# A change to a kernel

A Trainium2 kernel in raw Bass for eight cores. Each change is traced through the code before it is run; then its result is given, and at the end why.

## The inputs

From the reference program:

~~~python
kernel_name = 'mk_prb_d1_jaxref_2048_1445ce'
def setup_inputs(seed: int = 0):
    np.random.seed(seed)
    _w = jnp.asarray
    def _L0_attn_setup():
        import jax, jax.numpy as jnp
        import numpy as np
        EPS = 1e-15
        HEAD_DIM = 32
        PAD_VAL = 1.0
        key = jax.random.key(seed)
        k1, k2, k3, k4 = jax.random.split(key, 4)
        B, N, C = (2, 4096, 2048)
        s = 1.0 / np.sqrt(C).astype(np.float32)
        x = jax.random.normal(k1, (B, N, C), jnp.float32)
        w_qkv = jax.random.normal(k2, (3 * C, C), jnp.float32) * s
        w_proj = jax.random.normal(k3, (C, C), jnp.float32) * s
        b_proj = jax.random.normal(k4, (C,), jnp.float32) * 0.01
        return {'x': x, 'w_qkv': w_qkv, 'w_proj': w_proj, 'b_proj': b_proj}
    _L0_attn_in = _L0_attn_setup()
    def _L0_ffn_setup():
        import jax, jax.numpy as jnp
        import numpy as np
        DIM = 2048
        HIDDEN = 8192
        GROUP = 64
        def _ternary_weight(w, group_size):
            wb = w.astype(jnp.bfloat16)
            wg = wb.reshape(-1, group_size)
            scale = jnp.clip(jnp.mean(jnp.abs(wg), axis=-1, keepdims=True), 1e-08, None)
            q = jnp.clip(jnp.round(wg / scale), -1.0, 1.0)
            qs = (q * scale).reshape(w.shape).astype(w.dtype)
            return w + jax.lax.stop_gradient(qs - w)
        def _rms_norm(x):
            eps = jnp.asarray(jnp.finfo(x.dtype).eps, x.dtype)
            ms = jnp.mean(jnp.square(x), axis=-1, keepdims=True)
            return x * jax.lax.rsqrt(ms + eps)
        key = jax.random.key(seed)
        k_x, k_fc, k_proj = jax.random.split(key, 3)
        x = jax.random.normal(k_x, (4, 4096, DIM), dtype=jnp.float32)
        W_fc = jax.random.normal(k_fc, (HIDDEN, DIM), dtype=jnp.float32) / np.sqrt(DIM)
        W_proj = jax.random.normal(k_proj, (DIM, HIDDEN), dtype=jnp.float32) / np.sqrt(HIDDEN)
        return {'x': x, 'W_fc': W_fc, 'W_proj': W_proj}
    _L0_ffn_in = _L0_ffn_setup()
    _d = {
        "L0_attn_x": _L0_attn_in["x"],
        "L0_attn_w_qkv": _L0_attn_in["w_qkv"],
        "L0_attn_w_proj": _L0_attn_in["w_proj"],
        "L0_attn_b_proj": _L0_attn_in["b_proj"],
        "L0_ffn_W_fc": _L0_ffn_in["W_fc"],
        "L0_ffn_W_proj": _L0_ffn_in["W_proj"],
    }
    _x0 = _d["L0_attn_x"]
    _d["L0_attn_x"] = jax.random.normal(jax.random.fold_in(jax.random.key(seed), 1), (4, 2048, 2048), dtype=_x0.dtype)
    del _x0
    return _d
~~~

## The kernel

This version passes the check below. Parts that the changes do not touch are left out, as marked.

~~~python
import numpy as np
import concourse.bass as bass
import concourse.mybir as mybir
from concourse.bass_utils import run_bass_kernel_spmd
F32 = mybir.dt.float32
BF16 = mybir.dt.bfloat16
ALU = mybir.AluOpType
ACT = mybir.ActivationFunctionType
AXX = mybir.AxisListType.X
C = 2048
TOK = 2048
OWN = 1024
HID = 8192
NCH = 8
NUNIT = 16 * NCH
RT = 5
RR = 4
LN_EPS = 1e-5
ATT_EPS = 1e-15
RMS_EPS = float(np.finfo(np.float32).eps)
KV_X = [0, 1, 5, 6, 3, 4, 7]
KV_C = {1: 0, 4: 0, 5: 1, 6: 1}
NPROD = 28
def up_order():
    out = []
    for c in range(NCH):
        if c == 0:
            out += [(0, i, 0) for i in range(4)] + [(0, i, 1) for i in range(4)]
            out += [(0, i, t) for i in range(4, 8) for t in range(2)]
        else:
            out += [(c, i, t) for i in range(8) for t in range(2)]
    return out
UP = up_order()
def kv_tile(tt):
    m, i = divmod(tt, 4)
    n, blk = divmod(m, 2)
    pb, idx = divmod(n, 7)
    return pb, idx, blk, i
NTT = NPROD * 8
CTILES = [tt for tt in range(NTT) if kv_tile(tt)[1] in KV_C]
CIDX = {tt: k for k, tt in enumerate(CTILES)}
def build_program():
    nc = bass.Bass("TRN2", target_bir_lowering=False)
    def din(name, shape, dt=F32):
        return nc.dram_tensor(name, shape, dt, kind="ExternalInput").ap()
    def dint(name, shape, dt):
        return nc.dram_tensor(name, shape, dt, kind="Internal").ap()
    xd = din("xd", [16, 128, C])
    xr = din("xr", [16, 128, OWN])
    w1d = din("w1d", [64, 128, 16 * 128])
# ... lines 51 to 55 left out
    y = nc.dram_tensor("y", [16, 128, OWN], F32, kind="ExternalOutput").ap()
# ... lines 57 to 59 left out
    F0 = K0 + 8192
    def at(name, shape, dt, off):
        return nc.alloc_sbuf_tensor_at(name, [128] + shape, dt, offset=off)
# ... lines 63 to 65 left out
    st = at("st", [2, 24], F32, K0 + 6784)
    mv = at("mv", [2, 2], F32, K0 + 6976)
    sd = at("sd", [2, 1], F32, K0 + 7008)
    rs = at("rs", [2, 1], F32, K0 + 7040)
    nb = at("nb", [2, 1], F32, K0 + 7072)
    ks = at("ks", [16], F32, K0 + 7104)
    xnh = at("xnh", [16, OWN], BF16, F0)
# ... lines 73 to 75 left out
    trn = [at(f"trn{i}", [2048], BF16, F0 + 98304 + 4096 * i) for i in range(RT)]
    raw = [at(f"raw{i}", [2048], BF16, (F0 + 118784 + 4096 * i) if i < 3 else F0 + 200192) for i in range(RR)]
    pos = at("pos", [2048], BF16, F0 + 131072)
    neg = at("neg", [2048], BF16, F0 + 135168)
    s1 = at("s1", [256], F32, F0 + 139264)
    s1t = at("s1t", [256], F32, F0 + 140288)
    sg = at("sg", [32], F32, K0 + 7168)
    sgb = at("sgb", [32], BF16, K0 + 7296)
    sc = at("sc", [256], BF16, F0 + 141312)
    hf = at("hf", [256], BF16, F0 + 141824)
    nh = at("nh", [256], BF16, F0 + 142336)
    rt = [at(f"rt{i}", [512], F32, F0 + 142848 + 2048 * i) for i in range(2)]
    gt = [at(f"gt{i}", [512], F32, F0 + 146944 + 2048 * i) for i in range(2)]
    qt = [at(f"qt{i}", [512], F32, F0 + 151040 + 2048 * i) for i in range(2)]
    stg = [at(f"stg{i}", [512], F32, F0 + 155136 + 2048 * i) for i in range(4)]
    gs = [at(f"gs{i}", [512], F32, F0 + 163328 + 2048 * i) for i in range(2)]
    M0 = F0 + 167424
    xt = [at(f"xt{i}", [C], F32, M0 + 8192 * i) for i in range(2)]
    bnc = at("bnc", [2, 16, 256], BF16, M0 + 16384)
    bgx = [at(f"bgx{i}", [4, 2, 512], BF16, M0 + 8192 * i) for i in range(2)]
    bgf = [at(f"bgf{i}", [512], F32, M0 + 16384 + 2048 * i) for i in range(4)]
    bgo = at("bgo", [4, 2, 512], BF16, M0 + 24576)
    wr = [at(f"wr{i}", [8, 512], F32, F0 + 16384 * i) for i in range(4)]
    xo = [at(f"xo{i}", [8, 2, 512], BF16, F0 + o) for i, o in enumerate((118784, 65536, 81920))]
    wo = [at(f"wo{i}", [2, 8, 512], BF16, M0 + 16384 * i) for i in range(2)]
    u2 = at("u2", [8, 512], F32, F0 + 98304)
    u3 = at("u3", [8, 512], F32, F0 + 142848)
    cc = [at(f"cc{i}", [512], F32, F0 + 114688 + 2048 * i) for i in range(2)]
    kvt = [at(f"kvt{i}", [1056], BF16, F0 + 135168 + 2112 * i) for i in range(3)]
    t2 = at("t2", [2, 512], F32, F0 + 200192)
    bdh = at("bdh", [16, 128], BF16, F0 + 159232)
    bdl = at("bdl", [16, 128], BF16, F0 + 163328)
    wqr = [at(f"wqr{i}", [16, 128], F32, M0 + 16384 * i) for i in range(2)]
    wqo = [at(f"wqo{i}", [2, 16, 128], BF16, M0 + 16384 * i + 8192) for i in range(2)]
    xqh = at("xqh", [16, OWN], BF16, F0)
    xql = at("xql", [16, OWN], BF16, F0 + 32768)
# ... lines 112 to 115 left out
    qh = [at(f"qh{i}", [512], BF16, F0 + 149504 + 1024 * i) for i in range(3)]
    ql = [at(f"ql{i}", [512], BF16, F0 + 152576 + 1024 * i) for i in range(3)]
    rec = at("rec", [512], F32, F0 + 143360)
    att = [at(f"att{i}", [512], F32, F0 + 145408 + 2048 * i) for i in range(2)]
    fa = [at(f"fa{i}", [512], F32, F0 + 2048 * i) for i in range(3)]
    fx = [at(f"fx{i}", [512], F32, F0 + 6144 + 2048 * i) for i in range(3)]
    ft = at("ft", [512], F32, F0 + 12288)
    fo = [at(f"fo{i}", [512], F32, F0 + 14336 + 2048 * i) for i in range(3)]
    pb = [nc.alloc_psum_tensor(f"pb{i}", [128, 512], F32) for i in range(8)]
    def S(name):
        return nc.alloc_semaphore(name)
    s_cst = S("s_cst")
    s_x = [S("s_x0"), S("s_x1")]
    s_mv = S("s_mv")
    s_sd = S("s_sd")
    s_rs = S("s_rs")
    s_nrm = S("s_nrm")
    s_lnt = S("s_lnt")
    s_lnh = S("s_lnh")
    s_lnl = S("s_lnl")
    s_xst = S("s_xst")
    s_pst = S("s_pst")
    s_bgx = [S("s_bgx0"), S("s_bgx1")]
    s_pl = S("s_pl")
    s_bgh = S("s_bgh")
    s_bgl = S("s_bgl")
    s_bgs = S("s_bgs")
    s_raw = [S(f"s_raw{i}") for i in range(RR)]
    s_rf = S("s_rf")
    s_trn = S("s_trn")
# ... lines 146 to 178 left out
    s_nd = S("s_nd")
    s_at = S("s_at")
    s_ah = S("s_ah")
    s_al = S("s_al")
    s_fl = [S(f"s_fl{i}") for i in range(3)]
    s_out = [S(f"s_out{i}") for i in range(3)]
    LNP = {8 + 16 * (i // 4) + 2 * (i % 4): 8 + i for i in range(8)}
    BG = {34 + 5 * b + i: (b, i) for b in range(16) for i in range(5)}
    def is_up(u):
        return u % 16 < 8
    def up_groups(u):
        return [n for n, (c, i, t) in enumerate(UP) if 16 * c + i == u]
    def x_dst(t, q):
        if t < 8:
            return (xnh[:, 4 * q:4 * q + 4, 128 * t:128 * t + 128],
                    xnl[:, 4 * q:4 * q + 4, 128 * t:128 * t + 128])
        b = 128 * (t % 2)
        return (bnc[:, 0, 4 * q:4 * q + 4, b:b + 128],
                bnc[:, 1, 4 * q:4 * q + 4, b:b + 128])
    def b4(p):
        return p[:].rearrange("p (k t) -> p k t", k=4)
    def quarters(u):
        return (16, 128) if is_up(u) else (8, 256)
    with nc.Block() as block:
        @block.sync
        def _(e):
            e.dma_start(out=ct[:].rearrange("p a b -> p (a b)"), in_=cst[:, :]).then_inc(s_cst, 16)
            e.dma_start(out=bp[:], in_=bpd[:, :]).then_inc(s_cst, 16)
            def load_x(t):
                if t >= 2:
                    e.wait_ge(s_lnt, 4 * (t - 1))
                e.dma_start(out=xt[t % 2][:], in_=xd[t, :, :]).then_inc(s_x[t % 2], 16)
            def store_own(half):
                e.wait_ge(s_lnl, 16 * (half + 1))
                for f in range(2):
                    for k, src in enumerate((xnh, xnl)):
                        e.dma_start(out=xop[0, 2 * half + f, :, :, k, :],
                                    in_=src[:, 8 * f:8 * f + 8, 512 * half:512 * half + 512]
                                    ).then_inc(s_xst, 16)
            def store_peer(q):
                e.wait_ge(s_lnl, 4 * (10 + 2 * q))
                half, part = divmod(q, 2)
                for f in range(2):
                    for k in range(2):
                        e.dma_start(out=xop[1, 2 * half + f, :, :, k, 256 * part:256 * part + 256],
                                    in_=bnc[:, k, 8 * f:8 * f + 8, :]).then_inc(s_pst, 16)
# ... lines 225 to 228 left out
            for t in range(8, 16):
                load_x(t)
                if t == 8:
                    store_own(1)
                if t >= 10 and t % 2 == 0:
                    store_peer((t - 10) // 2)
            store_peer(3)
# ... lines 236 to 254 left out
            for m in range(2 * NPROD):
                n, blk = divmod(m, 2)
                if m == 0:
                    e.wait_ge(s_trn, NUNIT)
                elif m == 1:
                    e.wait_ge(s_dn, 32 * NCH)
# ... lines 261 to 275 left out
            def load_f(f):
                o, th = divmod(f, 2)
                if f >= 3:
                    e.wait_ge(s_qe, 32 + f - 2)
                e.dma_start(out=fa[f % 3][:], in_=acc[o, th, :, :]).then_inc(s_fl[f % 3], 16)
                e.dma_start(out=fx[f % 3][:], in_=xr[o, :, 512 * th:512 * th + 512]
                            ).then_inc(s_fl[f % 3], 16)
# ... lines 283 to 291 left out
            for i in range(3):
                e.wait_ge(s_out[i], 16 * len(range(i, 32, 3)))
        @block.gpsimd
        def _(e):
            def load_raw(u):
                if u >= NUNIT:
                    return
                if u >= RR:
                    e.wait_ge(s_rf, u - RR + 1)
                c, i = divmod(u, 16)
                src = w1d[8 * c + i, :, :] if i < 8 else w2d[8 * c + i - 8, :, :]
                e.dma_start(out=raw[u % RR][:], in_=src).then_inc(s_raw[u % RR], 16)
            def add_q(n):
                th = UP[n][2]
                before = [k for k in range(n) if UP[k][2] == th]
                e.wait_ge(s_q, n + 1)
                if before:
                    e.wait_ge(s_qa, before[-1] + 1)
                e.tensor_tensor(gs[th][:], gs[th][:], qt[n % 2][:], ALU.add).then_inc(s_qa, 1)
            def accumulate(k):
                o, th = divmod(k % 32, 2)
                e.wait_ge(s_dne, k + 1)
                if k < 32:
                    e.dma_start(out=acc[o, th, :, :], in_=stg[k % 4][:]).then_inc(s_acc[k % 4], 16)
                else:
                    e.dma_start(out=acc[o, th, :, :], in_=stg[k % 4][:],
                                accum_op=ALU.add).then_inc(s_acc[k % 4], 16)
            def sums(b, i, h):
                src = bgx[b % 2]
                f0, f1, f2, f3 = bgf
                if i < 2:
                    if i == 0 and h == 0:
                        e.wait_ge(s_bgx[b % 2], 16 * (b // 2 + 1))
                        if b:
                            e.wait_ge(s_bgl, b)
                    f, o = ((f0, 0), (f1, 2), (f2, 3), (f3, 1))[2 * i + h]
                    e.tensor_tensor(f[:], src[:, o, 0, :], src[:, o, 1, :], ALU.add).then_inc(s_pl, 1)
                elif i == 2 and h == 0:
                    e.wait_ge(s_pl, 12 * b + 4)
                    e.tensor_tensor(f2[:], f2[:], f1[:], ALU.add).then_inc(s_pl, 1)
                elif i == 2:
                    e.tensor_tensor(f1[:], f0[:], f1[:], ALU.subtract).then_inc(s_pl, 1)
                elif i == 3 and h == 0:
                    e.wait_ge(s_pl, 12 * b + 6)
                    e.tensor_tensor(f0[:], f2[:], f0[:], ALU.subtract).then_inc(s_pl, 1)
                elif i == 3:
                    e.wait_ge(s_pl, 12 * b + 7)
                    e.tensor_tensor(f3[:], f3[:], f0[:], ALU.subtract).then_inc(s_pl, 1)
                else:
                    e.wait_ge(s_bgh, 2 * b + h + 1)
                    for o, f in ((0, f2), (2, f1)) if h == 0 else ((1, f0), (3, f3)):
                        e.tensor_tensor(bgo[:, o, 1, :], f[:], bgo[:, o, 0, :], ALU.subtract).then_inc(s_pl, 1)
                    if h:
                        e.wait_ge(s_pl, 12 * b + 12)
                        e.engine_nop().then_inc(s_bgl, 1)
            def load_w(p, i):
                e.dma_start(out=wr[i][:].rearrange("p k t -> p (k t)"), in_=wkv[p, i, :, :]
                            ).then_inc(s_wr[i], 16)
            for u in range(RR):
                load_raw(u)
            e.memset(gs[0][:], 0.0).then_inc(s_gz, 1)
            e.memset(gs[1][:], 0.0).then_inc(s_gz, 1)
            e.wait_ge(s_gz, 2)
            for u in range(RR, 6):
                load_raw(u)
            for n in range(4):
                add_q(n)
            for u in range(NUNIT):
                load_raw(u + 6)
                if is_up(u):
                    for h, n in enumerate(up_groups(u)):
                        if n >= 4:
                            add_q(n)
                        if u in BG:
                            sums(*BG[u], h)
                else:
                    for k in range(4):
                        accumulate(32 * (u // 16) + 4 * (u % 16 - 8) + k)
                        if u in BG and k < 2:
                            sums(*BG[u], k)
                if 120 <= u < 124:
                    e.wait_ge(s_up, len(UP))
                    load_w(0, (0, 2, 1, 3)[u - 120])
            for p in range(1, 4):
                for i, last in ((1, 3), (2, 4), (0, 5), (3, 6)):
                    e.wait_ge(s_wop, 4 * (7 * (p - 1) + last + 1))
                    load_w(p, i)
            for o in range(32):
                if o < 2:
                    e.wait_ge(s_kvp, 8 * (NPROD - 1 + o))
                else:
                    e.wait_ge(s_wqs, o - 1)
                e.dma_start(out=wqr[o % 2][:].rearrange("p k t -> p (k t)"), in_=wqd[o, :, :]
                            ).then_inc(s_wqr[o % 2], 16)
        @block.tensor
        def _(e):
            e.wait_ge(s_cst, 32)
            def transposes(t, qs=range(4)):
                e.wait_ge(s_nrm, t + 1)
                for q in qs:
                    if 4 * t + q >= 2:
                        e.wait_ge(s_lnl, 4 * t + q - 1)
                    for k in range(4):
                        r = e.transpose(pb[6 + q % 2][:, 128 * k:128 * k + 128],
                                        xt[t % 2][:, 512 * q + 128 * k:512 * q + 128 * k + 128],
                                        ct[:, 1, :])
                    r.then_inc(s_lnt, 1)
            def up(n):
                c, i, th = UP[n]
                u = 16 * c + i
                e.wait_ge(s_trn, u + 1)
                e.wait_ge(s_lnl, 16 * (th + 1))
                if n >= 3:
                    e.wait_ge(s_upe, n - 2)
                w = trn[u % RT][:].rearrange("p (k t) -> p k t", k=16)
                t = slice(512 * th, 512 * th + 512)
                for k in range(16):
                    e.matmul(pb[n % 3][:], w[:, k, :], xnh[:, k, t], start=(k == 0), stop=False)
                    r = e.matmul(pb[n % 3][:], w[:, k, :], xnl[:, k, t], start=False, stop=(k == 15))
                r.then_inc(s_up, 1)
            def down(k):
# ... lines 413 to 415 left out
                e.wait_ge(s_trn, u + 1)
                if k >= 3:
                    e.wait_ge(s_dne, k - 2)
                w = trn[u % RT][:].rearrange("p (k t) -> p k t", k=8)
                t = slice(512 * th, 512 * th + 512)
                for j in range(8):
                    if r32 < 2:
                        e.wait_ge(s_lo, 16 * c + (2 * j + 1 + th if c else 15 + th))
                    lhs = w[:, j, 128 * (o % 2):128 * (o % 2) + 128]
                    e.matmul(pb[3 + k % 3][:], lhs, hh[:, j, t], start=(j == 0), stop=False)
                    r = e.matmul(pb[3 + k % 3][:], lhs, hl[:, j, t], start=False, stop=(j == 7))
                r.then_inc(s_dn, 1)
            transposes(0)
            transposes(1)
            transposes(2)
            transposes(3)
            up(0)
            transposes(4)
            up(1)
            transposes(5)
            up(2)
            transposes(6)
            up(3)
            transposes(7)
            for i in range(4):
                up(4 + i)
            for u in range(4, NUNIT):
                if is_up(u):
                    for n in up_groups(u):
                        up(n)
                else:
                    for k in range(4):
                        down(32 * (u // 16) + 4 * (u % 16 - 8) + k)
                        if k == 1 and u in LNP:
                            transposes(LNP[u], (0, 1))
                        if k == 1 and u - 1 in LNP:
                            transposes(LNP[u - 1], (2, 3))
                if u == 123:
                    e.wait_ge(s_qa, len(UP))
                    for th in range(2):
                        e.matmul(pb[6 + th][:], ct[:, 0, :], gs[th][:], start=True, stop=True
                                 ).then_inc(s_ms, 1)
            def vk(k):
                p, idx, blk, i = kv_tile(CTILES[k])
                ch = KV_C[idx]
                first = blk == 0 and i == 0 and idx in (1, 5)
                last = blk == 1 and i == 3 and idx in (4, 6)
                e.wait_ge(s_kvl, k + 1)
                if first and p:
                    e.wait_ge(s_vke, 4 * p + 1)
                elif first:
                    e.wait_ge(s_msr, 2)
                t = kvt[k % 3]
# ... lines 469 to 496 left out
            def attend(f):
                g, th = divmod(f, 2)
                if f == 0:
                    e.wait_ge(s_dnm, 1)
                e.wait_ge(s_qe, f + 1)
                if f >= 2:
                    e.wait_ge(s_at, f - 1)
                for ps, ah, al in ((pb[3 + f % 2], bdh, bdl), (pb[5 + f % 2], dnh, dnl)):
                    e.matmul(ps[:], ah[:, g, :], qh[f % 3][:], start=True, stop=False)
                    e.matmul(ps[:], al[:, g, :], qh[f % 3][:], start=False, stop=False)
                    r = e.matmul(ps[:], ah[:, g, :], ql[f % 3][:], start=False, stop=True)
                r.then_inc(s_nd, 1)
            e.wait_ge(s_xq, 16 * 8)
            for f in range(64):
# ... lines 511 to 522 left out
                for k in range(16):
                    if f == 32 and k in (3, 8):
                        attend(30 if k == 3 else 31)
                    if f in (32, 33) and k >= 14:
                        e.wait_ge(s_al, f - 3 + 2 * (k - 14))
                    e.matmul(pb[f % 3][:], w[:, 0, k, :], xh[:, k, t], start=(k == 0), stop=False)
                    e.matmul(pb[f % 3][:], w[:, 1, k, :], xh[:, k, t], start=False, stop=False)
                    r = e.matmul(pb[f % 3][:], w[:, 0, k, :], xl[:, k, t], start=False, stop=(k == 15))
                r.then_inc(s_qp, 1)
                if f == 0:
                    while done < len(CTILES):
                        vk(done)
                        done += 1
                if 2 <= f < 32:
                    attend(f - 2)
        @block.vector
        def _(e):
            def stats(t):
                b = t % 2
                e.wait_ge(s_x[b], 16 * (t // 2 + 1))
                for k in range(4):
                    e.bn_stats(st[:, b, 6 * k:6 * k + 6], xt[b][:, 512 * k:512 * k + 512])
                e.drain()
                e.bn_aggr(mv[:, b, :], st[:, b, :]).then_inc(s_mv, 1)
            def scale(t):
                b = t % 2
                e.wait_ge(s_sd, t + 1)
                e.reciprocal(rs[:, b, :], sd[:, b, :])
                e.drain()
                e.tensor_scalar(nb[:, b, :], mv[:, b, 0:1], -1.0, rs[:, b, :], ALU.mult, ALU.mult
                                ).then_inc(s_rs, 1)
            def low(t, qs=range(4)):
                for q in qs:
                    hi, lo = x_dst(t, q)
                    e.wait_ge(s_lnh, 4 * t + q + 1)
                    e.tensor_tensor(lo, b4(pb[6 + q % 2]), hi, ALU.subtract).then_inc(s_lnl, 1)
            def ternary(u, between=None):
                if u >= NUNIT:
                    if between:
                        between()
                    return
                a, n = quarters(u)
                def v(t):
                    return t[:].rearrange("p (k t) -> p k t", k=a)
                def bc(t):
                    return t[:, 0:n].rearrange("p (o t) -> p o t", o=1).broadcast_to([128, a, n])
                m = 64 // a
                w = v(raw[u % RR])
                if u:
                    e.wait_ge(s_trn, u)
                e.wait_ge(s_raw[u % RR], 16 * (u // RR + 1))
                e.tensor_reduce(s1[:, 0:n], raw[u % RR][:].rearrange("p (k t) -> p t k", k=a),
                                AXX, ALU.add, apply_absolute_value=True)
                e.drain()
                e.transpose(s1t[:, 0:n], s1[:, 0:n])
                e.drain()
                e.tensor_reduce(sg[:], s1t[:, 0:n].rearrange("p (g m) -> p g m", m=m), AXX, ALU.add)
                e.drain()
                e.tensor_scalar(sgb[:], sg[:], 1.0 / 64.0, 1e-8, ALU.mult, ALU.max)
                e.drain()
                e.transpose(sc[:, 0:n].rearrange("p (g m) -> p g m", m=m),
                            sgb[:].rearrange("p (g o) -> p g o", o=1).broadcast_to([128, 32, m]))
                e.drain()
                e.tensor_scalar(hf[:, 0:n], sc[:, 0:n], 0.5, None, ALU.mult)
                e.tensor_scalar(nh[:, 0:n], sc[:, 0:n], -0.5, None, ALU.mult)
                e.drain()
                e.tensor_tensor(v(pos), w, bc(hf), ALU.is_gt)
                e.tensor_tensor(v(neg), w, bc(nh), ALU.is_lt).then_inc(s_rf, 1)
                if between:
                    between()
                e.drain()
                e.tensor_tensor(pos[:], pos[:], neg[:], ALU.subtract)
                e.drain()
                if u >= RT:
                    v0 = u - RT
                    if is_up(v0):
                        e.wait_ge(s_up, max(up_groups(v0)) + 1)
                    else:
                        e.wait_ge(s_dn, 32 * (v0 // 16) + 4 * (v0 % 16 - 8) + 4)
                e.tensor_tensor(v(trn[u % RT]), v(pos), bc(sc), ALU.mult).then_inc(s_trn, 1)
            def square_low(n):
                c, i, th = UP[n]
                t = slice(512 * th, 512 * th + 512)
                e.wait_ge(s_hi, n + 1)
                e.tensor_tensor(hl[:, i, t], gt[n % 2][:], hh[:, i, t], ALU.subtract).then_inc(s_lo, 1)
            def prep_add(n, q):
                p, idx = divmod(n, 7)
# ... lines 610 to 615 left out
                if idx == 2:
                    e.tensor_tensor(a[:, s, :], b[:, s, :], a[:, s, :], ALU.subtract)
                    e.drain()
                    if n or q:
                        e.wait_ge(s_wop, 4 * n + q)
                    e.tensor_tensor(t2[:], c[:, s, :], a[:, s, :], ALU.subtract).then_inc(s_wa, 1)
                elif idx == 3:
                    e.tensor_tensor(b[:, s, :], c[:, s, :], b[:, s, :], ALU.subtract).then_inc(s_wa, 1)
                elif idx == 4:
                    e.tensor_tensor(d[:, s, :], d[:, s, :], c[:, s, :], ALU.subtract)
                    e.drain()
                    e.tensor_tensor(d[:, s, :], d[:, s, :], a[:, s, :], ALU.add).then_inc(s_wa, 1)
                else:
                    e.engine_nop().then_inc(s_wa, 1)
            def w_piece(n, q):
                s = slice(2 * q, 2 * q + 2)
                src = {0: wr[0], 1: wr[2], 3: wr[1], 4: wr[2], 5: wr[0], 6: wr[3]}
                return t2[:] if n % 7 == 2 else src[n % 7][:, s, :]
            def prep_low(n, q):
                s = slice(2 * q, 2 * q + 2)
                e.wait_ge(s_wh, 4 * n + q + 1)
                e.tensor_tensor(wo[n % 2][:, 1, s, :], w_piece(n, q), wo[n % 2][:, 0, s, :],
                                ALU.subtract).then_inc(s_wop, 1)
            stats(0)
            scale(0)
            stats(1)
            scale(1)
            low(0)
            stats(2)
            scale(2)
            low(1)
            ternary(0)
            stats(3)
            scale(3)
            low(2)
            low(3)
            ternary(1)
            stats(4)
            scale(4)
            stats(5)
            scale(5)
            ternary(2)
            low(4)
            ternary(3)
            low(5)
            square_low(0)
            stats(6)
            scale(6)
            low(6)
            square_low(1)
            stats(7)
            scale(7)
            low(7)
            square_low(2)
            square_low(3)
            for u in range(NUNIT):
                if u < 4:
                    ns = [4 + u]
                else:
                    ns = up_groups(u) if is_up(u) else []
                if u in LNP:
                    stats(LNP[u])
                    scale(LNP[u])
                if len(ns) == 2:
                    ternary(u + 4, lambda n=ns[0]: square_low(n))
                    square_low(ns[1])
                else:
                    ternary(u + 4)
                    for n in ns:
                        square_low(n)
                if u in LNP:
                    low(LNP[u], (0, 1))
                if u - 1 in LNP:
                    low(LNP[u - 1], (2, 3))
                if u >= 124:
                    prep_add(0, u - 124)
                    prep_low(0, u - 124)
                if u == 125:
                    for th in range(2):
                        e.wait_ge(s_ms, th + 1)
                        e.tensor_scalar(rsr[:, th, :], pb[6 + th][:], 1.0 / HID, None, ALU.mult
                                        ).then_inc(s_msv, 1)
                if u == 127:
# ... lines 699 to 714 left out
            def kv_low(k):
                t, c = kvt[k % 3], cc[k % 2]
                e.wait_ge(s_kvh, k + 1)
                e.scalar_tensor_tensor(t[:, 256:512], c[:, 0:256], 0.0, t[:, 0:256],
                                       ALU.max, ALU.subtract)
                v = t[:, 512:776].rearrange("p (g t) -> p g t", g=2)
                e.tensor_tensor(t[:, 776:1032].rearrange("p (g t) -> p g t", g=2),
                                c[:, 256:512].rearrange("p (g t) -> p g t", g=2), v[:, :, 0:128],
                                ALU.subtract).then_inc(s_kvl, 1)
            def heads_low(p):
                for ch in range(2):
                    for gi in range(2):
                        g, ps = 8 * ch + 2 * p + gi, pb[4 + 2 * ch + gi]
                        e.wait_ge(s_vkh, 4 * p + 2 * ch + gi + 1)
                        for j in range(4):
                            r = slice(32 * j, 32 * j + 32)
                            e.tensor_tensor(bdl[r, g, r], ps[r, r], bdh[r, g, r], ALU.subtract)
                        e.tensor_copy(ks[:, g:g + 1], ps[:, 128:129]).then_inc(s_vke, 1)
            def w_low(o):
                e.wait_ge(s_wqh, o + 1)
                e.tensor_tensor(wqo[o % 2][:, 1, :, :], wqr[o % 2][:], wqo[o % 2][:, 0, :, :],
                                ALU.subtract).then_inc(s_wqs, 1)
            pend = None
            for tt in range(NTT):
# ... lines 739 to 788 left out
            def attend(f):
                e.wait_ge(s_nd, f + 1)
                e.tensor_scalar(rec[:], pb[5 + f % 2][:], ATT_EPS, None, ALU.add)
                e.drain()
                e.reciprocal(rec[:], rec[:])
                e.drain()
                if f >= 2:
                    e.wait_ge(s_ah, f - 1)
                e.tensor_tensor(att[f % 2][:], pb[3 + f % 2][:], rec[:], ALU.mult).then_inc(s_at, 1)
            def att_low(f):
                g, th = divmod(f, 2)
                t = slice(512 * th, 512 * th + 512)
                e.wait_ge(s_ah, f + 1)
                e.tensor_tensor(atl[:, g, t], att[f % 2][:], ath[:, g, t], ALU.subtract).then_inc(s_al, 1)
            w_low(1)
            for f in range(32):
                e.wait_ge(s_qh, f + 1)
                e.scalar_tensor_tensor(ql[f % 3][:], pb[f % 3][:], 0.0, qh[f % 3][:],
                                       ALU.max, ALU.subtract).then_inc(s_qe, 1)
                if f >= 3:
                    att_low(f - 3)
# ... lines 810 to 819 left out
            for f in range(32):
# ... lines 821 to 826 left out
                e.wait_ge(s_qp, 32 + f + 1)
                e.tensor_tensor(ft[:], pb[(32 + f) % 3][:], ft[:], ALU.add)
                e.drain()
                if f >= 3:
                    e.wait_ge(s_out[f % 3], 16 * (f // 3))
                e.scalar_tensor_tensor(fo[f % 3][:], ft[:], bp[:, o:o + 1], fx[f % 3][:],
                                       ALU.add, ALU.add).then_inc(s_qe, 1)
                if th == 1 and 18 + o < 32:
                    w_low(18 + o)
        @block.scalar
        def _(e):
            e.wait_ge(s_cst, 32)
            def normalise(t):
                b = t % 2
                e.wait_ge(s_mv, t + 1)
                e.activation(sd[:, b, :], mv[:, b, 1:2], ACT.Sqrt, bias=bp[:, 16:17]).then_inc(s_sd, 1)
                e.wait_ge(s_rs, t + 1)
                e.activation(xt[b][:], xt[b][:], ACT.Identity, bias=nb[:, b, :], scale=rs[:, b, :]
                             ).then_inc(s_nrm, 1)
            def high(t, qs=range(4)):
                for q in qs:
                    hi, lo = x_dst(t, q)
                    e.wait_ge(s_lnt, 4 * t + q + 1)
                    if t >= 10 and t % 2 == 0 and q == 0:
                        e.wait_ge(s_pst, 64 * ((t - 8) // 2))
                    e.copy(hi, b4(pb[6 + q % 2])).then_inc(s_lnh, 1)
            def square(n):
                c, i, th = UP[n]
                t = slice(512 * th, 512 * th + 512)
                e.wait_ge(s_up, n + 1)
                e.activation(rt[n % 2][:], pb[n % 3][:], ACT.Relu).then_inc(s_upe, 1)
                e.drain()
                if n >= 2:
                    e.wait_ge(s_lo, n - 1)
                e.activation(gt[n % 2][:], rt[n % 2][:], ACT.Square)
                e.activation(hh[:, i, t], rt[n % 2][:], ACT.Square).then_inc(s_hi, 1)
                e.drain()
                if n >= 2:
                    e.wait_ge(s_qa, n - 1)
                e.activation(qt[n % 2][:], gt[n % 2][:], ACT.Square).then_inc(s_q, 1)
            def copy_out(k):
                e.wait_ge(s_dn, k + 1)
                if k >= 4:
                    e.wait_ge(s_acc[k % 4], 16 * (k // 4))
                e.copy(stg[k % 4][:], pb[3 + k % 3][:]).then_inc(s_dne, 1)
            def sums_high(b, h):
                e.wait_ge(s_pl, 12 * b + 6 + 2 * h)
                if b and h == 0:
                    e.wait_ge(s_bgs, 16 * b)
                for o, f in ((0, bgf[2]), (2, bgf[1])) if h == 0 else ((1, bgf[0]), (3, bgf[3])):
                    r = e.copy(bgo[:, o, 0, :], f[:])
                r.then_inc(s_bgh, 1)
            def prep_high(n, q):
                s = slice(2 * q, 2 * q + 2)
                src = {0: wr[0], 1: wr[2], 3: wr[1], 4: wr[2], 5: wr[0], 6: wr[3]}
                piece = t2[:] if n % 7 == 2 else src[n % 7][:, s, :]
                e.wait_ge(s_wa, 4 * n + q + 1)
                if n == 0 and q == 0:
                    e.wait_ge(s_bgs, 16 * 16)
                if n >= 2 and q == 0:
                    e.wait_ge(s_kvp, 8 * (n - 1))
                e.copy(wo[n % 2][:, 0, s, :], piece).then_inc(s_wh, 1)
            normalise(0)
            normalise(1)
            high(0)
            normalise(2)
            high(1)
            normalise(3)
            high(2)
            high(3)
            normalise(4)
            normalise(5)
            square(0)
            high(4)
            square(1)
            high(5)
            normalise(6)
            square(2)
            high(6)
            normalise(7)
            square(3)
            high(7)
            for u in range(NUNIT):
                if u in BG and BG[u][1] >= 3:
                    b, i = BG[u]
                    sums_high(b, i - 3)
                if u < 4:
                    square(4 + u)
                elif is_up(u):
                    for n in up_groups(u):
                        square(n)
                else:
                    if u in LNP:
                        normalise(LNP[u])
                    for k in range(4):
                        copy_out(32 * (u // 16) + 4 * (u % 16 - 8) + k)
                        if k == 1 and u in LNP:
                            high(LNP[u], (0, 1))
                        if k == 1 and u - 1 in LNP:
                            high(LNP[u - 1], (2, 3))
                if u >= 124:
                    prep_high(0, u - 124)
                if u == 126:
                    for th in range(2):
                        e.wait_ge(s_msv, th + 1)
                        e.activation(rsr[:, th, :], rsr[:, th, :], ACT.Sqrt, bias=bp[:, 17:18]
                                     ).then_inc(s_msr, 1)
            def kv_high(k):
                t, c = kvt[k % 3], cc[k % 2]
                e.wait_ge(s_kve, CTILES[k] + 1)
                if k == 0:
                    e.wait_ge(s_vke, 1)
                if k >= 3:
                    e.wait_ge(s_vk, k - 2)
                e.activation(t[:, 0:256], c[:, 0:256], ACT.Relu)
                v = t[:, 512:776].rearrange("p (g t) -> p g t", g=2)
                e.copy(v[:, :, 0:128], c[:, 256:512].rearrange("p (g t) -> p g t", g=2)).then_inc(s_kvh, 1)
            def heads_high(p):
                for ch in range(2):
                    for gi in range(2):
                        g, ps = 8 * ch + 2 * p + gi, pb[4 + 2 * ch + gi]
                        e.wait_ge(s_vk, 32 * (p + 1))
                        for j in range(4):
                            r = slice(32 * j, 32 * j + 32)
                            q = e.copy(bdh[r, g, r], ps[r, r])
                        q.then_inc(s_vkh, 1)
            def w_high(o):
                e.wait_ge(s_wqr[o % 2], 16 * (o // 2 + 1))
                if o >= 2:
                    e.wait_ge(s_qp, 2 * (o - 1))
                e.copy(wqo[o % 2][:, 0, :, :], wqr[o % 2][:]).then_inc(s_wqh, 1)
            for tt in range(NTT):
                p, idx, blk, i = kv_tile(tt)
# ... lines 960 to 968 left out
            def att_high(f):
                g, th = divmod(f, 2)
                t = slice(512 * th, 512 * th + 512)
                e.wait_ge(s_at, f + 1)
                e.copy(ath[:, g, t], att[f % 2][:]).then_inc(s_ah, 1)
            heads_high(3)
            w_high(1)
            for f in range(32):
                e.wait_ge(s_qp, f + 1)
                if f >= 3:
                    e.wait_ge(s_nd, f - 2)
                e.activation(qh[f % 3][:], pb[f % 3][:], ACT.Relu).then_inc(s_qh, 1)
                if f >= 2:
                    att_high(f - 2)
# ... lines 983 to 989 left out
def unlay(yc):
    return yc.reshape(C, OWN).T
def lay_weights(wqkv, wproj, wfc, wdn, bias):
    f = np.float32
    w1 = wfc.reshape(NCH, 128, 8, 128, 16).transpose(0, 2, 3, 4, 1)
# ... lines 995 to 1014 left out
def lay_tokens(x, core):
    b, half = divmod(core, 2)
    own, peer = x[b, half * OWN:(half + 1) * OWN], x[b, (1 - half) * OWN:(2 - half) * OWN]
    both = np.concatenate([own, peer])
    xd = np.ascontiguousarray(both.reshape(16, 128, 128, 16).transpose(0, 1, 3, 2)).reshape(16, 128, C)
    xr = np.ascontiguousarray(own.T).reshape(16, 128, OWN)
    return dict(xd=xd, xr=xr)
# ... lines 1022 to 1036 left out
~~~

## The check

Each version is built for the chip and then run in the instruction-level simulator with its race detector on. The run must end, and the outputs must be finite and agree with the reference within bounds. A version can fail by a data race, a semaphore race, a deadlock, NaN or inf, wrong values, a read of memory that it has not written, or a refusal by the build. The simulator fills memory that was never written with NaN and refuses most reads of bytes that still belong to an earlier tile.

## Change 1, to the kernel above

~~~diff
--- before.py
+++ after.py
@@ -22,14 +22,16 @@
 KV_C = {1: 0, 4: 0, 5: 1, 6: 1}
 NPROD = 28
 def up_order():
-    out = []
+    out = [(0, 0, 0), (0, 1, 0), (0, 0, 1), (0, 1, 1)]
     for c in range(NCH):
-        if c == 0:
-            out += [(0, i, 0) for i in range(4)] + [(0, i, 1) for i in range(4)]
-            out += [(0, i, t) for i in range(4, 8) for t in range(2)]
-        else:
-            out += [(c, i, t) for i in range(8) for t in range(2)]
+        out += [(c, i, t) for i in range(2 if c == 0 else 0, 8) for t in range(2)]
     return out
+def made_in(u):
+    if u < 8:
+        return {2: [3, 4], 3: [5], 4: [6], 5: [7, 8], 6: [9], 7: [10]}[u]
+    if u < 12:
+        return [u + 3]
+    return [15, 16] if u == 12 else [u + 4]
 UP = up_order()
 def kv_tile(tt):
     m, i = divmod(tt, 4)
@@ -91,6 +93,8 @@
     gs = [at(f"gs{i}", [512], F32, F0 + 163328 + 2048 * i) for i in range(2)]
     M0 = F0 + 167424
     xt = [at(f"xt{i}", [C], F32, M0 + 8192 * i) for i in range(2)]
+    xown = [xt[0], xt[1], at("xa0", [C], F32, F0 + 65536), at("xa1", [C], F32, F0 + 73728),
+            at("xb0", [C], F32, M0 + 16384), at("xb1", [C], F32, M0 + 24576), xt[0], xt[1]]
     bnc = at("bnc", [2, 16, 256], BF16, M0 + 16384)
     bgx = [at(f"bgx{i}", [4, 2, 512], BF16, M0 + 8192 * i) for i in range(2)]
     bgf = [at(f"bgf{i}", [512], F32, M0 + 16384 + 2048 * i) for i in range(4)]
@@ -125,7 +129,7 @@
     def S(name):
         return nc.alloc_semaphore(name)
     s_cst = S("s_cst")
-    s_x = [S("s_x0"), S("s_x1")]
+    s_x = [S(f"s_x{i}") for i in range(6)]
     s_mv = S("s_mv")
     s_sd = S("s_sd")
     s_rs = S("s_rs")
@@ -188,6 +192,12 @@
         return u % 16 < 8
     def up_groups(u):
         return [n for n, (c, i, t) in enumerate(UP) if 16 * c + i == u]
+    def x_src(t):
+        if t < 6:
+            return xown[t], s_x[t], 16
+        return xt[t % 2], s_x[t % 2], 16 * ((t - 2) // 2)
+    def ln_bank(t, q):
+        return pb[(6, 7, 3, 4)[q]] if t < 8 else pb[6 + q % 2]
     def x_dst(t, q):
         if t < 8:
             return (xnh[:, 4 * q:4 * q + 4, 128 * t:128 * t + 128],
@@ -205,9 +215,12 @@
             e.dma_start(out=ct[:].rearrange("p a b -> p (a b)"), in_=cst[:, :]).then_inc(s_cst, 16)
             e.dma_start(out=bp[:], in_=bpd[:, :]).then_inc(s_cst, 16)
             def load_x(t):
-                if t >= 2:
+                if 6 <= t < 8:
+                    e.wait_ge(s_lnt, 4 * (t - 5))
+                elif t >= 8:
                     e.wait_ge(s_lnt, 4 * (t - 1))
-                e.dma_start(out=xt[t % 2][:], in_=xd[t, :, :]).then_inc(s_x[t % 2], 16)
+                buf, sem, _ = x_src(t)
+                e.dma_start(out=buf[:], in_=xd[t, :, :]).then_inc(sem, 16)
             def store_own(half):
                 e.wait_ge(s_lnl, 16 * (half + 1))
                 for f in range(2):
@@ -347,21 +360,28 @@
             def load_w(p, i):
                 e.dma_start(out=wr[i][:].rearrange("p k t -> p (k t)"), in_=wkv[p, i, :, :]
                             ).then_inc(s_wr[i], 16)
-            for u in range(RR):
-                load_raw(u)
+            load_raw(0)
             e.memset(gs[0][:], 0.0).then_inc(s_gz, 1)
             e.memset(gs[1][:], 0.0).then_inc(s_gz, 1)
+            e.wait_ge(s_x[1], 16)
+            load_raw(1)
+            e.wait_ge(s_x[3], 16)
+            load_raw(2)
+            load_raw(3)
             e.wait_ge(s_gz, 2)
-            for u in range(RR, 6):
-                load_raw(u)
-            for n in range(4):
-                add_q(n)
-            for u in range(NUNIT):
+            load_raw(4)
+            load_raw(5)
+            add_q(0)
+            add_q(1)
+            load_raw(6)
+            add_q(2)
+            add_q(3)
+            load_raw(7)
+            for u in range(2, NUNIT):
                 load_raw(u + 6)
                 if is_up(u):
                     for h, n in enumerate(up_groups(u)):
-                        if n >= 4:
-                            add_q(n)
+                        add_q(n)
                         if u in BG:
                             sums(*BG[u], h)
                 else:
@@ -389,11 +409,15 @@
             def transposes(t, qs=range(4)):
                 e.wait_ge(s_nrm, t + 1)
                 for q in qs:
-                    if 4 * t + q >= 2:
+                    if 1 <= t < 8:
+                        e.wait_ge(s_lnl, 4 * t + q - 3)
+                    elif t == 8:
+                        e.wait_ge(s_lnl, 29 + q if q < 2 else 31 + q)
+                    elif t > 8:
                         e.wait_ge(s_lnl, 4 * t + q - 1)
                     for k in range(4):
-                        r = e.transpose(pb[6 + q % 2][:, 128 * k:128 * k + 128],
-                                        xt[t % 2][:, 512 * q + 128 * k:512 * q + 128 * k + 128],
+                        r = e.transpose(ln_bank(t, q)[:, 128 * k:128 * k + 128],
+                                        x_src(t)[0][:, 512 * q + 128 * k:512 * q + 128 * k + 128],
                                         ct[:, 1, :])
                     r.then_inc(s_lnt, 1)
             def up(n):
@@ -425,21 +449,16 @@
                     e.matmul(pb[3 + k % 3][:], lhs, hh[:, j, t], start=(j == 0), stop=False)
                     r = e.matmul(pb[3 + k % 3][:], lhs, hl[:, j, t], start=False, stop=(j == 7))
                 r.then_inc(s_dn, 1)
-            transposes(0)
-            transposes(1)
-            transposes(2)
-            transposes(3)
+            for t in range(4):
+                transposes(t)
             up(0)
             transposes(4)
             up(1)
-            transposes(5)
+            for t in range(5, 8):
+                transposes(t)
             up(2)
-            transposes(6)
             up(3)
-            transposes(7)
-            for i in range(4):
-                up(4 + i)
-            for u in range(4, NUNIT):
+            for u in range(2, NUNIT):
                 if is_up(u):
                     for n in up_groups(u):
                         up(n)
@@ -539,9 +558,10 @@
         def _(e):
             def stats(t):
                 b = t % 2
-                e.wait_ge(s_x[b], 16 * (t // 2 + 1))
+                buf, sem, count = x_src(t)
+                e.wait_ge(sem, count)
                 for k in range(4):
-                    e.bn_stats(st[:, b, 6 * k:6 * k + 6], xt[b][:, 512 * k:512 * k + 512])
+                    e.bn_stats(st[:, b, 6 * k:6 * k + 6], buf[:, 512 * k:512 * k + 512])
                 e.drain()
                 e.bn_aggr(mv[:, b, :], st[:, b, :]).then_inc(s_mv, 1)
             def scale(t):
@@ -555,7 +575,7 @@
                 for q in qs:
                     hi, lo = x_dst(t, q)
                     e.wait_ge(s_lnh, 4 * t + q + 1)
-                    e.tensor_tensor(lo, b4(pb[6 + q % 2]), hi, ALU.subtract).then_inc(s_lnl, 1)
+                    e.tensor_tensor(lo, b4(ln_bank(t, q)), hi, ALU.subtract).then_inc(s_lnl, 1)
             def ternary(u, between=None):
                 if u >= NUNIT:
                     if between:
@@ -636,53 +656,54 @@
                 e.wait_ge(s_wh, 4 * n + q + 1)
                 e.tensor_tensor(wo[n % 2][:, 1, s, :], w_piece(n, q), wo[n % 2][:, 0, s, :],
                                 ALU.subtract).then_inc(s_wop, 1)
+            ternary(0)
             stats(0)
             scale(0)
             stats(1)
             scale(1)
+            stats(2)
             low(0)
-            stats(2)
             scale(2)
+            stats(3)
             low(1)
-            ternary(0)
-            stats(3)
             scale(3)
             low(2)
+            stats(4)
+            scale(4)
             low(3)
             ternary(1)
-            stats(4)
-            scale(4)
             stats(5)
+            low(4)
             scale(5)
-            ternary(2)
-            low(4)
-            ternary(3)
-            low(5)
             square_low(0)
             stats(6)
+            low(5)
             scale(6)
-            low(6)
             square_low(1)
             stats(7)
+            low(6)
             scale(7)
             low(7)
+            ternary(2)
             square_low(2)
             square_low(3)
-            for u in range(NUNIT):
-                if u < 4:
-                    ns = [4 + u]
-                else:
-                    ns = up_groups(u) if is_up(u) else []
+            for u in range(2, NUNIT):
+                ns = up_groups(u) if is_up(u) else []
                 if u in LNP:
                     stats(LNP[u])
                     scale(LNP[u])
-                if len(ns) == 2:
-                    ternary(u + 4, lambda n=ns[0]: square_low(n))
+                units = made_in(u)
+                if len(units) == 2 and ns:
+                    ternary(units[0], lambda: square_low(ns[0]))
+                    ternary(units[1], lambda: square_low(ns[1]))
+                elif len(units) == 2:
+                    ternary(units[0])
+                    ternary(units[1])
+                elif ns:
+                    ternary(units[0], lambda: square_low(ns[0]))
                     square_low(ns[1])
                 else:
-                    ternary(u + 4)
-                    for n in ns:
-                        square_low(n)
+                    ternary(units[0])
                 if u in LNP:
                     low(LNP[u], (0, 1))
                 if u - 1 in LNP:
@@ -841,7 +862,8 @@
                 e.wait_ge(s_mv, t + 1)
                 e.activation(sd[:, b, :], mv[:, b, 1:2], ACT.Sqrt, bias=bp[:, 16:17]).then_inc(s_sd, 1)
                 e.wait_ge(s_rs, t + 1)
-                e.activation(xt[b][:], xt[b][:], ACT.Identity, bias=nb[:, b, :], scale=rs[:, b, :]
+                buf = x_src(t)[0]
+                e.activation(buf[:], buf[:], ACT.Identity, bias=nb[:, b, :], scale=rs[:, b, :]
                              ).then_inc(s_nrm, 1)
             def high(t, qs=range(4)):
                 for q in qs:
@@ -849,7 +871,7 @@
                     e.wait_ge(s_lnt, 4 * t + q + 1)
                     if t >= 10 and t % 2 == 0 and q == 0:
                         e.wait_ge(s_pst, 64 * ((t - 8) // 2))
-                    e.copy(hi, b4(pb[6 + q % 2])).then_inc(s_lnh, 1)
+                    e.copy(hi, b4(ln_bank(t, q))).then_inc(s_lnh, 1)
             def square(n):
                 c, i, th = UP[n]
                 t = slice(512 * th, 512 * th + 512)
@@ -893,26 +915,24 @@
             high(1)
             normalise(3)
             high(2)
+            normalise(4)
             high(3)
-            normalise(4)
-            normalise(5)
             square(0)
             high(4)
+            normalise(5)
             square(1)
             high(5)
             normalise(6)
-            square(2)
             high(6)
             normalise(7)
+            high(7)
+            square(2)
             square(3)
-            high(7)
-            for u in range(NUNIT):
+            for u in range(2, NUNIT):
                 if u in BG and BG[u][1] >= 3:
                     b, i = BG[u]
                     sums_high(b, i - 3)
-                if u < 4:
-                    square(4 + u)
-                elif is_up(u):
+                if is_up(u):
                     for n in up_groups(u):
                         square(n)
                 else:
~~~

### Trace

1. Hunks in order.
- `up_order`: chunk 0 begins (0,0,0),(0,1,0),(0,0,1),(0,1,1), then i=2..7 with both halves. New `made_in`.
- `xown`: tiles 2,3 at F0+65536 and F0+73728; tiles 4,5 at M0+16384 and M0+24576; tiles 6,7 back in `xt`.
- `s_x` grows from 2 to 6; new `x_src`; new `ln_bank` (banks 6,7,3,4 for t<8).
- `load_x` waits change.
- GpSimd prologue: `load_raw` order and new waits on `s_x[1]`, `s_x[3]`; loop from u=2.
- `transposes`: waits, banks, source. PE prologue reordered, loop from u=2.
- `stats`, `low`, `normalise`, `high` use the helpers; Vector and Scalar prologues reordered; `ternary` is driven by `made_in`.

2. Indices. For chunk 0 and i>=2, n = 4+2(i-2)+t = 2i+t, so `len(UP)` is 4+12+112 = 128 as before. `up_groups(0)`=[0,2], `up_groups(1)`=[1,3], `up_groups(2)`=[4,5]. Units made: 0,1,2 in the prologue; 3,4 (u=2), 5, 6, 7,8 (u=5), 9, 10, 11, 12, 13, 14, 15,16 (u=12), then u+4. The sequence is gapless, as `e.wait_ge(s_trn, u)` requires. Past 127, `ternary` returns.

3. Do the new x buffers collide? xb0 and xb1 fill M0+16384..M0+32768 = F0+200192, where `raw3` begins: they touch without overlap. They share bytes with `bnc`, first written by `high(8)`, whose transposes follow `transposes(5)` on PE. xa0/xa1 fill F0+65536..81920; the lines placing xnl, hh and hl are left out. If that region is `hh`, the first write is `square(0)`, after `s_up`; `up(0)` waits `s_lnl` 16, so tiles 2 and 3 have been transposed and evacuated. An `hl` there is written later still. Nothing printed shows a conflict.

4. Loads. s_x[0] takes tiles 0,6,8,...: `16 * ((t - 2) // 2)` gives 32 for t=6 and 48 for t=8, which matches; s_x[1] likewise for 7 and 9. Reuse: tile 6 waits `s_lnt` 4 (tile 0 transposed), tile 7 waits 8, tile 8 waits 28 (tile 6). Each load is therefore issued after the previous increment of its semaphore landed. Can GpSimd's `e.wait_ge(s_x[1], 16)` be met by tile 7's increments? Tile 7 needs `s_lnt` 8, which needs tile 1 normalised, which needs its full 16 first. The first 16 belong to tile 1 alone.

5. Banks. For 1<=t<8, `4 * t + q - 3` equals 4(t-1)+q+1, the count after `low(t-1, q)`, the last reader of that bank. For t=8, q=0,1 wait 29 and 30 (tile 7's readers of 6 and 7); q=2,3 wait 33 and 34 (tile 8's q=0,1). For t>8 the formula is the old one. Does `down(0)` write pb[3] while tile 7 is being read there? `up(2)` has th=1 and waits `s_lnl` 32, and precedes every `down` on PE; pb[4] is covered too. The Trainium skill warns that engines meeting in one bank and quadrant collide; these counts keep them apart.

6. Prologue deadlock, Vector against Scalar. `scale(2)` needs the Sqrt in `normalise(2)`, after `high(0)`, which needs only `transposes(0)`. `low(1)`: `high(1)` follows `normalise(2)`, released by `scale(2)`. `scale(4)`: `normalise(4)` follows `high(2)`, fed by `transposes(2)`, which wait for tile 1's lows, already issued. `low(3)`: `high(3)` follows `normalise(4)`. `square(0)` needs `s_trn` 1 and `s_lnl` 16, both given. `low(4)` follows `square(0)`; `scale(5)` follows `high(4)`. `low(5)` needs `square(1)`, hence `up(1)`, hence `s_trn` 2: `ternary(1)` precedes it. `low(6)`, `scale(7)`, `low(7)` match `high(6)`, `normalise(7)`, `high(7)`. Closed.

7. GpSimd in the prologue. load 4 needs `s_rf` 1 and load 5 needs 2 (`ternary(1)`). `add_q(0)` and `add_q(1)` come before `load_raw(6)`, which waits `s_rf` 3 from `ternary(2)`. `square(2)` needs `s_qa` 1, already given, so `square_low(3)` proceeds. `load_raw(7)` needs `ternary(3)` at u=2, whose raw 3 was loaded early; `square(4)` needs `s_qa` 3, from `add_q(2)` ahead of that load.

8. Loop, u=3..7. At u=4, `square(8)` needs `s_qa` 7: `add_q(6)` follows `load_raw(9)`, `s_rf` 6, `ternary(5)` at u=3. At u=5, `ternary(8)` wants raw 8 (loaded after `s_rf` 5) and `s_up` 8, while `square_low(11)` needs `s_qa` 9 for `square(10)`: `add_q(8)` after `load_raw(10)`, `s_rf` 7, `ternary(6)`. At u=7, `square(14)` needs `add_q(12)`, after `load_raw(12)`, `s_rf` 9, `ternary(8)`. All are earlier in Vector order.

9. u=8..12. `stats(8)` and `scale(8)` meet `normalise(8)` after `square(15)`, which needs `s_qa` 14. At u=9, `low(8,(2,3))` sits behind `copy_out(4)`, needing `accumulate(0)` after `load_raw(14)`, `s_rf` 11, `ternary(10)`. At u=12, `ternary(16)` waits `s_dn` 16; `down(15)` needs `copy_out(12)`, hence `accumulate(8)`, after `load_raw(16)`, `s_rf` 13, `ternary(12)` at u=9. From u=13 the lookahead is the old u+4.

10. Small state. `scale(2)` rewrites `nb[:, 0]` after `s_sd` 3, issued by Scalar behind `normalise(0)`; its queue is strict FIFO per the Trainium skill. `stats(2)` rewrites mv[:, 0] after `scale(0)` consumed both `s_sd` and mv. The lambdas over `ns` run at once, so late binding is harmless. `trn[0]` is rewritten by `ternary(5)` after `s_up` 3 = max(0,2)+1. In chunk 0, `down` waits `s_lo` 15/16, where n=14 and 15 are still (7,0) and (7,1).

11. Remaining doubt. The unprinted sync lines probably hold loads 0..7 and `store_own(0)`. Had that store come before `load_x(4)`, its `s_lnl` 16 would need `low(3)`, now behind `stats(4)`. No printed line shows that, so it only lowers confidence.

12. Forecast. The riskiest new access is tiles 2,3 over F0+65536, closed by `up(0)`'s `e.wait_ge(s_lnl, 16 * (th + 1))` ahead of `square(0)`, if the region is `hh` or `hl`; pb[3]/pb[4] are closed by `up(2)`'s wait of 32. The version is expected to pass.

Verdict before the run: it passes the check (chance of passing: 86 in 100).

### Result

The version passed the check. It also gave the right result on a Trainium2 chip.

## Why change 1 passed

A near version deadlocked:

~~~text
DeadlockException: Deadlock detected!
simulate(): machine quiescent with 5 timeline(s) still parked — deadlock:
  Core 0: DVE waits for ACT, ACT waits for DVE.
  Core 0: DVE is stuck at I-21809 (EventSemaphore, just before kernel.py:578): s_lnh (Sem112) is 12 and must be >= 13. ACT I-27404 (TensorCopy, kernel.py:874) would add 1, but comes 3 instructions after I-27401, where ACT is stuck; 51 more instructions would add to it.
[cut]
~~~

From that version to this one:

~~~diff
--- before.py
+++ after.py
@@ -670,6 +670,6 @@
             low(2)
             stats(4)
+            scale(4)
             low(3)
-            scale(4)
             ternary(1)
             stats(5)
~~~

The change moves `normalise(4)` ahead of `high(3)` on Scalar, so Vector must issue `scale(4)` before it waits in `low(3)`. The line that keeps this right is `scale(4)` placed directly after `stats(4)`.

`normalise(4)` does its Sqrt, which raises `s_sd` to 5, then runs `e.wait_ge(s_rs, t + 1)`, a wait for 5. Only `scale(4)` supplies that count. `low(3)` first runs `e.wait_ge(s_lnh, 4 * t + q + 1)`, a wait for 13. Only `high(3)`, queued behind `normalise(4)`, supplies that.

The near version had `low(3)` before `scale(4)`. Its message fits: `s_lnh` is 12, from `high(0)` to `high(2)`, and DVE wants 13. ACT's `I-27404` would add it, three instructions past the stuck `I-27401`. The message names the DVE and ACT cycle. ACT's own wait is cut, but three instructions before the first copy of `high(3)` the code has the wait for `s_rs` to reach 5: after it come the Identity activation, the `s_lnt` wait and that copy. The other parked timelines are likely dependants.

In the kernel before the change, `low(3)` also preceded `scale(4)`, but there Scalar ran `high(3)` before `normalise(4)`. The message shows the deciding rule: ACT's copy cannot run past the instruction where its queue is stuck, so Vector may not wait for that copy ahead of the instruction that would free ACT. The two prologues need not match in every other place. The chip run of this version was right; the near version on a chip is not run.

The trace in hindsight. Step 6 decided it: "`high(3)` follows `normalise(4)`", with `normalise(4)` reachable through tile 1's lows. It walked `scale(4)` before `low(3)`, as the code does, without saying that the swap would deadlock. Step 12 named other accesses as riskiest.

Recounted: `low(3)` wants `s_lnh` 13 to 16, `s_rs` 5 comes from `scale(4)`, `ternary(16)` waits `s_dn` 16, and `square(14)` needs `s_qa` 13, given by `add_q(12)`.

Steps 3 and 11 rested on left-out lines. The pass settles that no race was found over F0+65536..81920 and that the hidden load and store order does not deadlock.

To carry over. When a per-tile chain that crosses Vector and Scalar is reordered in both prologues, check for each wait that its producer is not queued behind an instruction of the other engine that needs something still later on this queue; here `scale(4)` must precede `low(3)` once `normalise(4)` precedes `high(3)`.
